# Second layer norm of layer 0 moved from the Activation engine to the Vector engine, with the layer 1 slots of row scaling, combine and expert-input work rearranged

A Trainium2 kernel in raw Bass, reviewed for correctness before it was run.

## The reference

~~~python
import numpy as np
import jax
import jax.numpy as jnp
def _softmax(x, axis=-1):
    return jax.nn.softmax(x, axis=axis)
def _gelu(x):
    return jax.nn.gelu(x, approximate=True)
def _silu(x):
    return jax.nn.silu(x)
def _sigmoid(x):
    return jax.nn.sigmoid(x)
def _layernorm(x, axis=-1, eps=1e-05):
    m = jnp.mean(x, axis=axis, keepdims=True)
    v = jnp.var(x, axis=axis, keepdims=True)
    return (x - m) / jnp.sqrt(v + eps)
def _scatter_add(tgt, idx, src, axis=0):
    return tgt.at[idx].add(src)
def _segment_sum(src, seg, n):
    return jax.ops.segment_sum(src, seg, n)
kernel_name = 'mk_adaln_d2_jaxref_r8_a4f2d6'
def setup_inputs(seed: int=0):
    np.random.seed(seed)
    _w = jnp.asarray
    def _L0_attn_setup():
        import jax, jax.numpy as jnp
        import numpy as np
        D_MODEL = 128
        HEADS = 16
        SCALE = float(np.sqrt(D_MODEL / HEADS))
        key = jax.random.key(seed)
        ks = jax.random.split(key, 5)
        B, S, D = (4, 256, D_MODEL)
        q = jax.random.normal(ks[0], (B, S, D), dtype=jnp.float32)
        init = 0.02
        wq = jax.random.normal(ks[1], (D, D), dtype=jnp.float32) * init
        wk = jax.random.normal(ks[2], (D, D), dtype=jnp.float32) * init
        wv = jax.random.normal(ks[3], (D, D), dtype=jnp.float32) * init
        wo = jax.random.normal(ks[4], (D, D), dtype=jnp.float32) * init
        return {'q': q, 'wq': wq, 'wk': wk, 'wv': wv, 'wo': wo}
    _L0_attn_in = _L0_attn_setup()
    def _L0_ffn_setup():
        import jax, jax.numpy as jnp
        import numpy as np
        from jax import lax
        LOKAL_GRUP = 7
        TOP_K = 2
        EPS = 1e-08
        CACHE_BONUS = 0.1
        def _route(tokens, uzman_embeddings, onbellek_durumu):
            sim = tokens @ uzman_embeddings.T
            _, local_idx = lax.top_k(sim, LOKAL_GRUP)
            t_norm = tokens / (jnp.linalg.norm(tokens, axis=-1, keepdims=True) + EPS)
            e_norm = uzman_embeddings / (jnp.linalg.norm(uzman_embeddings, axis=-1, keepdims=True) + EPS)
            local_embs = e_norm[local_idx]
            scores = jnp.einsum('nld,nd->nl', local_embs, t_norm)
            scores = scores + CACHE_BONUS * onbellek_durumu[local_idx]
            top_scores, top_local = lax.top_k(scores, TOP_K)
            global_idx = jnp.take_along_axis(local_idx, top_local, axis=1)
            weights = jax.nn.softmax(top_scores, axis=-1)
            return (global_idx, lax.stop_gradient(weights))
        key = jax.random.key(seed)
        ks = jax.random.split(key, 6)
        B, S, D, E, H = (2, 256, 128, 8, 512)
        return {'x': jax.random.normal(ks[0], (B, S, D), jnp.float32), 'uzman_embeddings': jax.random.normal(ks[1], (E, D), jnp.float32) * 0.01, 'W1': jax.random.normal(ks[2], (E, D, H), jnp.float32) * 0.02, 'b1': jax.random.normal(ks[3], (E, H), jnp.float32) * 0.02, 'W2': jax.random.normal(ks[4], (E, H, D), jnp.float32) * 0.02, 'b2': jax.random.normal(ks[5], (E, D), jnp.float32) * 0.02, 'onbellek_durumu': jnp.ones((E,), jnp.float32)}
    _L0_ffn_in = _L0_ffn_setup()
    _L0_c = _w((lambda *s: np.random.randn(*s).astype(np.float32) * 0.05)(8, 128))
    _L0_wmod = _w((lambda *s: np.random.randn(*s).astype(np.float32) * 0.05)(128, 6 * 128) * 128 ** (-0.5))
    def _L1_attn_setup():
        import jax, jax.numpy as jnp
        import numpy as np
        DIM = 128
        key = jax.random.key(seed)
        kx, kw = jax.random.split(key)
        x = jax.random.normal(kx, (4, 256, DIM), dtype=jnp.float32)
        W_qkv = jax.random.normal(kw, (3 * DIM, DIM), dtype=jnp.float32) * DIM ** (-0.5)
        return {'x': x, 'W_qkv': W_qkv}
    _L1_attn_in = _L1_attn_setup()
    def _L1_ffn_setup():
        import jax, jax.numpy as jnp
        import numpy as np
        E, D, H = (8, 128, 512)
        B, S = (4, 512)
        TEMPERATURE = 1.0
        key = jax.random.key(seed)
        ks = jax.random.split(key, 7)
        sc = 0.02
        return {'x': jax.random.normal(ks[0], (B, S, D), dtype=jnp.float32), 'W1': jax.random.normal(ks[1], (E, D, H), dtype=jnp.float32) * sc, 'b1': jax.random.normal(ks[2], (E, H), dtype=jnp.float32) * sc, 'W2': jax.random.normal(ks[3], (E, H, D), dtype=jnp.float32) * sc, 'b2': jax.random.normal(ks[4], (E, D), dtype=jnp.float32) * sc, 'Wr': jax.random.normal(ks[5], (D, E), dtype=jnp.float32) * sc, 'br': jax.random.normal(ks[6], (E,), dtype=jnp.float32) * sc}
    _L1_ffn_in = _L1_ffn_setup()
    _L1_c = _w((lambda *s: np.random.randn(*s).astype(np.float32) * 0.05)(8, 128))
    _L1_wmod = _w((lambda *s: np.random.randn(*s).astype(np.float32) * 0.05)(128, 6 * 128) * 128 ** (-0.5))
    _d = {'L0_attn_q': _L0_attn_in['q'], 'L0_attn_wq': _L0_attn_in['wq'], 'L0_attn_wk': _L0_attn_in['wk'], 'L0_attn_wv': _L0_attn_in['wv'], 'L0_attn_wo': _L0_attn_in['wo'], 'L0_ffn_uzman_embeddings': _L0_ffn_in['uzman_embeddings'], 'L0_ffn_W1': _L0_ffn_in['W1'], 'L0_ffn_b1': _L0_ffn_in['b1'], 'L0_ffn_W2': _L0_ffn_in['W2'], 'L0_ffn_b2': _L0_ffn_in['b2'], 'L0_ffn_onbellek_durumu': _L0_ffn_in['onbellek_durumu'], 'L0_c': _L0_c, 'L0_wmod': _L0_wmod, 'L1_attn_W_qkv': _L1_attn_in['W_qkv'], 'L1_ffn_W1': _L1_ffn_in['W1'], 'L1_ffn_b1': _L1_ffn_in['b1'], 'L1_ffn_W2': _L1_ffn_in['W2'], 'L1_ffn_b2': _L1_ffn_in['b2'], 'L1_ffn_Wr': _L1_ffn_in['Wr'], 'L1_ffn_br': _L1_ffn_in['br'], 'L1_c': _L1_c, 'L1_wmod': _L1_wmod}
    _x0 = _d['L0_attn_q']
    _d['L0_attn_q'] = jax.random.normal(jax.random.fold_in(jax.random.key(seed), 1), (8, 512, 128), dtype=_x0.dtype)
    del _x0
    return _d
def reference(L0_attn_q, L0_attn_wq, L0_attn_wk, L0_attn_wv, L0_attn_wo, L0_ffn_uzman_embeddings, L0_ffn_W1, L0_ffn_b1, L0_ffn_W2, L0_ffn_b2, L0_ffn_onbellek_durumu, L0_c, L0_wmod, L1_attn_W_qkv, L1_ffn_W1, L1_ffn_b1, L1_ffn_W2, L1_ffn_b2, L1_ffn_Wr, L1_ffn_br, L1_c, L1_wmod):
    def _L0_attn_ref(q, wq, wk, wv, wo):
        import jax, jax.numpy as jnp
        import numpy as np
        D_MODEL = 128
        HEADS = 16
        SCALE = float(np.sqrt(D_MODEL / HEADS))
        B, S, D = q.shape
        Q = jnp.einsum('bsd,ed->bse', q, wq)
        K = jnp.einsum('bsd,ed->bse', q, wk)
        V = jnp.einsum('bsd,ed->bse', q, wv)
        scores = jnp.einsum('bqe,bke->bqk', Q, K) / SCALE
        attn = jax.nn.softmax(scores, axis=-1)
        out = jnp.einsum('bqk,bke->bqe', attn, V)
        out = jnp.transpose(out, (0, 2, 1)).reshape(B, S, D)
        return jnp.einsum('bsd,ed->bse', out, wo)
    def _L0_ffn_ref(x, uzman_embeddings, W1, b1, W2, b2, onbellek_durumu):
        import jax, jax.numpy as jnp
        import numpy as np
        from jax import lax
        LOKAL_GRUP = 7
        TOP_K = 2
        EPS = 1e-08
        CACHE_BONUS = 0.1
        def _route(tokens, uzman_embeddings, onbellek_durumu):
            sim = tokens @ uzman_embeddings.T
            _, local_idx = lax.top_k(sim, LOKAL_GRUP)
            t_norm = tokens / (jnp.linalg.norm(tokens, axis=-1, keepdims=True) + EPS)
            e_norm = uzman_embeddings / (jnp.linalg.norm(uzman_embeddings, axis=-1, keepdims=True) + EPS)
            local_embs = e_norm[local_idx]
            scores = jnp.einsum('nld,nd->nl', local_embs, t_norm)
            scores = scores + CACHE_BONUS * onbellek_durumu[local_idx]
            top_scores, top_local = lax.top_k(scores, TOP_K)
            global_idx = jnp.take_along_axis(local_idx, top_local, axis=1)
            weights = jax.nn.softmax(top_scores, axis=-1)
            return (global_idx, lax.stop_gradient(weights))
        B, S, D = x.shape
        tokens = x.reshape(-1, D)
        global_idx, weights = _route(tokens, uzman_embeddings, onbellek_durumu)
        h = jnp.einsum('nd,edh->enh', tokens, W1) + b1[:, None, :]
        h = jax.nn.gelu(h, approximate=False)
        out_all = jnp.einsum('enh,ehd->end', h, W2) + b2[:, None, :]
        N = tokens.shape[0]
        out_sel = out_all[global_idx, jnp.arange(N)[:, None]]
        out = jnp.sum(weights[..., None] * out_sel, axis=1)
        return out.reshape(B, S, D)
    def _L1_attn_ref(x, W_qkv):
        import jax, jax.numpy as jnp
        import numpy as np
        DIM = 128
        qkv = jnp.einsum('bnd,ed->bne', x, W_qkv)
        B, N, _ = qkv.shape
        qkv = qkv.reshape(B, N, 3, DIM).transpose(2, 0, 1, 3)
        q, k, v = (qkv[0], qkv[1], qkv[2])
        scale = DIM ** (-0.5)
        attn = jnp.einsum('bnd,bmd->bnm', q * scale, k)
        attn = jax.nn.softmax(attn, axis=-1)
        out = jnp.einsum('bnm,bmd->bnd', attn, v)
        return out
    def _L1_ffn_ref(x, W1, b1, W2, b2, Wr, br):
        import jax, jax.numpy as jnp
        import numpy as np
        E, D, H = (8, 128, 512)
        B, S = (4, 512)
        TEMPERATURE = 1.0
        routing_logits = (x @ Wr + br) / TEMPERATURE
        routing_probs = jax.nn.softmax(routing_logits, axis=-1)
        indices = jnp.argmax(routing_probs, axis=-1)
        out = jnp.zeros_like(x)
        num_experts = W1.shape[0]
        for i in range(num_experts):
            mask = (indices == i).astype(x.dtype)[..., None]
            xi = x * mask
            h = jax.nn.relu(xi @ W1[i] + b1[i])
            out = out + (h @ W2[i] + b2[i])
        return out
    x = L0_attn_q
    mod = (_silu(L0_c) @ L0_wmod).reshape(L0_c.shape[0], 6, 1, -1)
    sa, ca, ga, sb, cb, gb = (mod[:, 0], mod[:, 1], mod[:, 2], mod[:, 3], mod[:, 4], mod[:, 5])
    ga = (2 * (ga >= 0) - 1) * jnp.maximum(jnp.abs(ga), 0.25)
    gb = (2 * (gb >= 0) - 1) * jnp.maximum(jnp.abs(gb), 0.25)
    h = _layernorm(x, axis=-1) * (1 + ca) + sa
    x = x + ga * _L0_attn_ref(h, L0_attn_wq, L0_attn_wk, L0_attn_wv, L0_attn_wo)
    h = _layernorm(x, axis=-1) * (1 + cb) + sb
    x = x + gb * _L0_ffn_ref(h, L0_ffn_uzman_embeddings, L0_ffn_W1, L0_ffn_b1, L0_ffn_W2, L0_ffn_b2, L0_ffn_onbellek_durumu)
    mod = (_silu(L1_c) @ L1_wmod).reshape(L1_c.shape[0], 6, 1, -1)
    sa, ca, ga, sb, cb, gb = (mod[:, 0], mod[:, 1], mod[:, 2], mod[:, 3], mod[:, 4], mod[:, 5])
    ga = (2 * (ga >= 0) - 1) * jnp.maximum(jnp.abs(ga), 0.25)
    gb = (2 * (gb >= 0) - 1) * jnp.maximum(jnp.abs(gb), 0.25)
    h = _layernorm(x, axis=-1) * (1 + ca) + sa
    x = x + ga * _L1_attn_ref(h, L1_attn_W_qkv)
    h = _layernorm(x, axis=-1) * (1 + cb) + sb
    x = x + gb * _L1_ffn_ref(h, L1_ffn_W1, L1_ffn_b1, L1_ffn_W2, L1_ffn_b2, L1_ffn_Wr, L1_ffn_br)
    return x
_drawn_inputs = setup_inputs
def setup_inputs(seed=0):
    import zlib
    import numpy as np
    out = dict(_drawn_inputs(seed))
    spreads = {'L0_ffn_onbellek_durumu': (1.0, 0.6)}
    factors = {'L0_attn_wq': 8.0,
     'L0_attn_wk': 8.0,
     'L0_attn_wv': 8.0,
     'L0_attn_wo': 8.0,
     'L0_ffn_uzman_embeddings': 6.397,
     'L0_ffn_W1': 5.97,
     'L0_ffn_b1': 8.0,
     'L0_ffn_W2': 5.9,
     'L0_ffn_b2': 8.0,
     'L0_c': 5.555,
     'L0_wmod': 5.404,
     'L1_ffn_W1': 3.796,
     'L1_ffn_b1': 8.0,
     'L1_ffn_W2': 3.089,
     'L1_ffn_b2': 3.906,
     'L1_ffn_Wr': 3.449,
     'L1_ffn_br': 8.0}
    for name, (base, spread) in spreads.items():
        noise = np.random.default_rng([zlib.crc32(name.encode()), seed]).standard_normal(out[name].shape)
        drawn = base * np.exp(spread * noise) if base else spread * noise
        out[name] = jnp.asarray(drawn.astype(out[name].dtype))
    for name, factor in factors.items():
        out[name] = (out[name] * factor).astype(out[name].dtype)
    return out
~~~

## The kernel before

This version passed the check below.

Parts that the change does not touch are left out, as marked.

~~~python
from contextlib import ExitStack
import concourse.bass as bass
from concourse import mybir
P = 128
F32 = mybir.dt.float32
BF16 = mybir.dt.bfloat16
I32 = mybir.dt.int32
ALU = mybir.AluOpType
ACT = mybir.ActivationFunctionType
AX = mybir.AxisListType
NB = 8
S = 512
D = 128
J = S // P
E = 8
HID = 512
HC = HID // P
TOPK = [2, 1]
NR = [2 * E, E]
GROUPS = [(3, 5), (4, 4)]
FIRST = [(0, n) for n, _ in GROUPS]
GT = [[J * n for n in group] for group in GROUPS]
NC = [[TOPK[L] * n for n in GT[L]] for L in (0, 1)]
NT = [[c + E for c in NC[L]] for L in (0, 1)]
ALL = [sum(n) for n in NT]
MAX_GT, MAX_NC, MAX_NT = [max(max(a) for a in x) for x in (GT, NC, NT)]
RING = 8
LEAD = [3, 2]
BIAS = 4
ROUTE_AT = [(1, 0), (1, 1), (1, 2), (1, 3), (2, 0), (2, 1), (2, 3)]
SP, PE, Activation, DVE = (mybir.EngineType.SP, mybir.EngineType.PE, mybir.EngineType.Activation, mybir.EngineType.DVE)
LN_EPS = 1e-5
NORM_EPS = 1e-8
CACHE_BONUS = 0.1
BIG = 3.0e38
MAGIC = 0x5F3759DF
def adaln_kernel(nc, L0_attn_q, L0_attn_wq, L0_attn_wk, L0_attn_wv, L0_attn_wo,
# ... lines 38 to 42 left out
    C_D, WMOD_D = [L0_c, L1_c], [L0_wmod, L1_wmod]
    SCALE = [(D / 16) ** -0.5, D ** -0.5]
    xs_d = [nc.dram_tensor(f"xs_scratch{g}", (max(NT[0][g], NT[1][g]) * P, D), F32, kind="Internal").ap() for g in (0, 1)]
    ys_d = [[nc.dram_tensor(f"ys_scratch{L}{g}", (NT[L][g] * P, D), F32, kind="Internal").ap() for g in (0, 1)]
            for L in (0, 1)]
    mod_d = [nc.dram_tensor(f"mod_scratch{L}", (NB, 4 * D), F32, kind="Internal").ap() for L in (0, 1)]
    b2_d = nc.dram_tensor("b2_scratch", (E, D), F32, kind="Internal").ap()
    ctx = ExitStack()
    with ctx:
        def sb(name, shape, dt=F32):
            return ctx.enter_context(nc.sbuf_tensor(name, shape, dt))
        def sem(name):
            return ctx.enter_context(nc.semaphore(name))
        def sem2(name):
            return [sem(f"{name}_{L}") for L in (0, 1)]
        ps_a = ctx.enter_context(nc.psum_tensor("ps_a", [P, 512], F32))
        ps_b = ctx.enter_context(nc.psum_tensor("ps_b", [P, 512], F32))
        ps_s = ctx.enter_context(nc.psum_tensor("ps_s", [P, 2, 512], F32))
        ps_p = ctx.enter_context(nc.psum_tensor("ps_p", [P, 2, 512], F32))
        ps_o = ctx.enter_context(nc.psum_tensor("ps_o", [P, 2, 512], F32))
        X = sb("X", [P, NB * J, D])
# ... lines 64 to 66 left out
        MB = sb("MB", [P, NB, 3, D])
        GBB = [sb(f"GBB_{L}", [P, NB, D]) for L in (0, 1)]
        H = sb("H", [P, NB * J, D])
        Hc = sb("Hc", [P, 2, J, D])
        xn = sb("xn", [P, 2, J, D])
        hT = sb("hT", [P, 2, S])
        gT = sb("gT", [P, 2, S])
        V = sb("V", [P, 2, J, D])
# ... lines 75 to 85 left out
        A = [sb(f"A_{L}", [P, D]) for L in (0, 1)]
        WvT = [sb(f"WvT_{L}", [P, D]) for L in (0, 1)]
        woT = sb("woT", [P, D])
        WG = sb("WG", [P, 2, D])
        RW = [sb(f"RW_{L}", [P, NR[L]]) for L in (0, 1)]
# ... lines 91 to 103 left out
        stats = sb("stats", [P, 2, 2, J, 6])
        mv = sb("mv", [P, 2, NB + 5, J, 2])
        var = sb("var", [P, 3, NB + 5, J])
        rdev = sb("rdev", [P, 3, NB + 5, J])
        newton = sb("newton", [P, 2, 3, J])
        nb = sb("nb", [P, 2, NB + 5, J])
# ... lines 110 to 116 left out
        M = sb("M", [P, E * MAX_NC])
# ... lines 118 to 142 left out
        in_c, in_w = sem2("in_c"), sem2("in_w")
        in_x = [sem(f"in_x_{b}") for b in range(NB)]
        in_moe = sem2("in_moe")
        consts = sem("consts")
        s_act, s_pe, s_dve = sem("setup_act"), sem("setup_pe"), sem("setup_dve")
        rows_ready = sem("rows_ready")
        mod_out, mod_in = sem2("mod_out"), sem2("mod_in")
        b2_out, b2_in = sem("b2_out"), sem("b2_in")
        xs_zero = sem("xs_zero")
        chain = sem("dve_chain")
        pool_chain = sem("pool_chain")
        ln1_ready = sem2("ln1_ready")
        xn_ready = sem2("xn_ready")
        xn_chain = sem2("xn_chain")
        h_tr = sem2("h_tr")
        hT_ready = sem2("hT_ready")
        g_mm = sem2("g_mm")
        gT_ready = sem2("gT_ready")
        v_mm = sem2("v_mm")
        v_ready = sem2("v_ready")
        s_mm = sem2("s_mm")
        negm_ready = sem2("negm_ready")
        exp_done = sem2("exp_done")
        rinv_ready = sem2("rinv_ready")
        pt_mm = sem2("pt_mm")
        pt_ready = sem2("pt_ready")
        pv_mm = sem2("pv_mm")
        o_done = sem2("o_done")
        wg_ready = sem2("wg_ready")
        y_mm = sem("y_mm")
        y_add = sem("y_add")
        ln2_ready = sem2("ln2_ready")
        hn_ready = sem2("hn_ready")
        hc_ready = sem2("hc_ready")
        hkeep = [[sem(f"hkeep_{L}_{u}") for u in (0, 1)] for L in (0, 1)]
        p_tr = sem2("p_tr")
        hT2_ready = sem2("hT2_ready")
        r_mm = sem2("r_mm")
        r_ready = sem2("r_ready")
        sq_ready = sem("sq_ready")
        weights_ready = sem("weights_ready")
        m_ready, rank_mm, rank_read, route_done = sem("m_ready"), sem("rank_mm"), sem("rank_read"), sem("route_done")
        gap_ready, gap_exp = sem("gap_ready"), sem("gap_exp")
        scat = [[sem(f"scat_{L}_{g}") for g in (0, 1)] for L in (0, 1)]
        ld = [[sem(f"ld_{L}_{h}") for h in (0, 1)] for L in (0, 1)]
        w1_in = [[sem(f"w1_in_{L}_{r}") for r in range(4)] for L in (0, 1)]
        st = [[sem(f"st_{L}_{h}") for h in (0, 1)] for L in (0, 1)]
        xt_mm = sem2("xt_mm")
        xT_ready = sem2("xT_ready")
        up_mm = sem2("up_mm")
        hTm_ready = sem2("hTm_ready")
        dn_mm = sem2("dn_mm")
        y_ready = sem2("y_ready")
        gat_end = [sem(f"gat_end_{c}") for c in range(GT[1][1])]
        gat = [sem(f"gat_{r}") for r in range(RING)]
        scaled = sem("scaled")
        rows_used = sem2("rows_used")
        comb_done = sem2("comb_done")
        stored = sem("stored")
        paced = {
            "pe": h_tr + g_mm + v_mm + s_mm + pt_mm + pv_mm + [y_mm] + p_tr + r_mm + xt_mm + up_mm + dn_mm,
            "act": hT_ready + gT_ready + v_ready + [sq_ready] + exp_done + pt_ready + [o_done[0]] + hT2_ready + xT_ready + hTm_ready,
            "dve": ln1_ready + negm_ready + rinv_ready + [o_done[1], y_add] + hc_ready + r_ready
                   + y_ready + comb_done,
            "pool": xn_ready + wg_ready,
        }
        def gathered(L, t):
            uses = t // RING + 1
            return 32 * uses if L == 0 else 32 * (NB * J // RING) + 16 * uses
        def upto(n):
            return min(n, NB)
        def experts(engine, q):
            return nc.values_load_multi_w_load_instructions(
                eid[0:1, bass.ds(q * 4, 4)], engines=[engine], min_val=0, max_val=E - 1,
                skip_runtime_bounds_check_because="it counts experts up to E - 1")[1]
# ... lines 218 to 222 left out
        def _(sp):
            for L in (0, 1):
                for u in (0, 1):
                    sp.sem_inc(hkeep[L][u], 16)
                for h in (0, 1):
                    sp.sem_inc(st[L][h], 16)
            def load_batch(b):
                sp.dma_start(X[:, b * J:(b + 1) * J, :], L0_attn_q[b].rearrange("(p j) d -> p j d", j=J)).then_inc(in_x[b], 16)
            def load_mods(L):
                sp.dma_start(MB[:, :, :, :].rearrange("p b m d -> p b (m d)"),
                             mod_d[L][:, 0:3 * D].partition_broadcast(P)).then_inc(mod_in[L], 16)
                sp.dma_start(GBB[L][:, :, :], mod_d[L][:, 3 * D:4 * D].partition_broadcast(P)).then_inc(mod_in[L], 16)
# ... lines 235 to 279 left out
            def rows(scratch, t):
                return scratch[bass.ds(t * P, 2 * P), :].rearrange("(k p) d -> p k d", p=P)
            def fetch(L, g, q, g_a=0, g_b=0, stores=2, first=False):
                e = experts(SP, q)
# ... lines 284 to 293 left out
            def keep(L, q):
                sp.wait_ge(hc_ready[L], BIAS + q + 1)
                sp.dma_start(H[:, q * J:(q + 1) * J, :], Hc[:, q % 2, :, :]).then_inc(hkeep[L][q % 2], 16)
            sp.wait_ge(xs_zero, 32)
            for L in (0, 1):
                for q in range(NB - 1):
                    keep(L, q)
                NG, NQ = NT[L][0] // 4, ALL[L] // 4
# ... lines 302 to 334 left out
        def _(pe):
# ... lines 336 to 382 left out
            def head_v(L, b):
                pe.wait_ge(hT_ready[L], BIAS + b + 1)
                pe.wait_ge(hT2_ready[L], BIAS + b - 2)
                if L == 1:
                    pe.wait_ge(wg_ready[1], BIAS + b + 1)
                w = WvT[0][:, :] if L == 0 else WG[:, b % 2, :]
                for j in range(J):
                    last = mm(ps_a[:, j * P:(j + 1) * P], hT[:, b % 2, j * P:(j + 1) * P], w, start=True, stop=True)
# ... lines 391 to 420 left out
            def post_tr(L, q):
                pe.wait_ge(hc_ready[L], BIAS + q + 1)
                pe.wait_ge(v_ready[L], BIAS + upto(q + 3))
                pe.wait_ge(hT_ready[L], BIAS + upto(q + 4))
                for j in range(J):
                    last = tr(ps_a[:, j * P:(j + 1) * P], Hc[:, q % 2, j, :], ident[:, :])
                last.then_inc(p_tr[L], 1)
            def router(L, q):
                pe.wait_ge(hT2_ready[L], BIAS + q + 1)
# ... lines 430 to 436 left out
            def ranks(L, g):
                n = E * NC[L][g]
                pe.wait_ge(m_ready, 2 * L + g + 1)
                if g == 0:
                    pe.wait_ge(r_ready[L], BIAS + FIRST[L][1] + 1)
                    before, total = ps_b[:, 0:n], ps_b[:, n:2 * n]
                else:
# ... lines 444 to 507 left out
            for L in (0, 1):
                NG, NQ = NT[L][0] // 4, ALL[L] // 4
# ... lines 510 to 557 left out
        def _(pool):
# ... lines 559 to 578 left out
            for L in (0, 1):
# ... lines 580 to 582 left out
                last.then_inc(consts, 1)
            def normalise(L, b):
                u = b % 2
                pool.wait_ge(ln1_ready[L], BIAS + b + 1)
                pool.wait_ge(h_tr[L], BIAS + b - 1)
                def wide(stat):
                    return stat.unsqueeze(2).to_broadcast([P, J, D])
                g.tensor_tensor(xn[:, u, :, :], X[:, b * J:(b + 1) * J, :], wide(rdev[:, 1, b + 3 - LEAD[L], :]), ALU.mult).then_inc(xn_chain[L], 1)
                pool.wait_ge(xn_chain[L], b + 1)
                g.tensor_tensor(xn[:, u, :, :], xn[:, u, :, :], wide(nb[:, 1, b + 3 - LEAD[L], :]), ALU.add).then_inc(xn_ready[L], 1)
            def scale_weights(L, b):
                pool.wait_ge([y_mm, v_mm[1]][L], BIAS + b - 1)
                g.tensor_tensor(WG[:, b % 2, :], [woT, WvT[1]][L][:, :], MB[:, b, 0, :], ALU.mult).then_inc(wg_ready[L], 1)
            def scatter(L, grp):
                pool.wait_ge(route_done, 2 * L + grp + 1)
                for u in (0, 1):
                    pool.wait_ge(hkeep[L][u], 16 + 16 * ((FIRST[L][grp] + GROUPS[L][grp] + 1 - u) // 2))
                if L == 0 and grp == 0:
                    pool.wait_ge(xs_zero, 32)
                for c in range(NC[L][grp]):
                    g.indirect_dma_start(out=xs_d[grp], out_offset=bass.IndirectOffsetOnAxis(ap=slot[:, grp, c:c + 1], axis=0),
                                         in_=H[:, FIRST[L][grp] * J + c % GT[L][grp], :], in_offset=None).then_inc(scat[L][grp], 16)
            def gather(L, t):
                grp = int(t >= GT[L][0])
                if t >= RING:
                    pool.wait_ge(rows_used[L], (t - RING) // J + 1)
                for k in range(TOPK[L]):
                    c = t - FIRST[L][grp] * J + k * GT[L][grp]
                    g.indirect_dma_start(out=yg[:, t % RING, k, :], out_offset=None, in_=ys_d[L][grp],
                                         in_offset=bass.IndirectOffsetOnAxis(ap=slot[:, grp, c:c + 1], axis=0)).then_inc(gat[t % RING], 16)
# ... lines 613 to 615 left out
            pool.wait_ge(in_x[0], 16)
            normalise(0, 0)
            normalise(0, 1)
            for L in (0, 1):
                if L == 1:
                    normalise(1, 0)
                    normalise(1, 1)
                    pool.wait_ge(mod_in[1], 32)
                    scale_weights(1, 0)
# ... lines 625 to 628 left out
                for b in range(NB):
                    left = range(NB * J)[GT[0][0] + b * J + J:][:J] if L == 1 else ()
                    for t in left[:2]:
                        gather(0, t)
                    if b + 2 < NB:
                        normalise(L, b + 2)
                    if L == 0 and b == 0:
                        pool.wait_ge(mod_in[0], 32)
# ... lines 637 to 643 left out
                    for t in left[2:]:
                        gather(0, t)
                    if b == FIRST[L][1] + 2:
                        scatter(L, 0)
                scatter(L, 1)
# ... lines 649 to 657 left out
        def _(act):
            bias(act, "act")
            fn = nc.scalar.activation
            def evac(out_, in_):
                return fn(out_, in_, ACT.Copy)
            def setup(L):
                act.wait_ge(in_c[L], 16)
                fn(silu_c[:, 0, :], crow[:, 0, :], ACT.Exp, scale=-1.0).then_inc(s_act, 1)
            def head_h(L, b):
                act.wait_ge(h_tr[L], BIAS + b + 1)
                src = ps_a[:, :].rearrange("p (j t) -> p j t", j=J)
                dst = hT[:, b % 2, :].rearrange("p (t j) -> p j t", j=J) if L == 0 else hT[:, b % 2, :].rearrange("p (j t) -> p j t", j=J)
                fn(dst, src, ACT.Identity, bias=saT[L][:, b:b + 1], scale=caT[L][:, b:b + 1]).then_inc(hT_ready[L], 1)
            def head_g(L, b):
# ... lines 672 to 676 left out
            def exps(L, n):
                act.wait_ge(negm_ready[L], BIAS + n + 1)
                act.wait_ge(pt_mm[L], BIAS + n - 1)
                k = n % 8
                fn(prob[:, n % 2, :], ps_s[:, n % 2, :], ACT.Exp, bias=negm[:, k:k + 1],
                   accum_out=rowsum[:, k:k + 1]).then_inc(exp_done[L], 1)
            def prob_out(L, n):
                act.wait_ge(pt_mm[L], BIAS + n + 1)
                act.wait_ge(pv_mm[L], BIAS + n - 1)
                evac(probT[:, n % 2, :, :], ps_p[:, n % 2, :].rearrange("p (c q) -> p c q", c=J)).then_inc(pt_ready[L], 1)
            def attn_out(n):
                act.wait_ge(pv_mm[0], BIAS + n + 1)
                act.wait_ge(rinv_ready[0], BIAS + n + 1)
                if n % J == 0:
                    act.wait_ge(y_mm, BIAS + n // J)
                k = n % 8
                fn(On[:, n % J, :], ps_o[:, n % 2, 0:D], ACT.Copy, scale=rinv[:, k:k + 1]).then_inc(o_done[0], 1)
            def post(L, q):
                act.wait_ge(p_tr[L], BIAS + q + 1)
                act.wait_ge(r_mm[L], BIAS + q)
                evac(hT2[:, :], ps_a[:, :]).then_inc(hT2_ready[L], 1)
            def normalise(L, q):
                act.wait_ge(ln2_ready[L], q + 1)
                act.wait_ge(p_tr[L], BIAS + q - 1)
                if q >= 2:
                    act.wait_ge(hkeep[L][q % 2], 16 + 16 * (q // 2))
                for j in range(J):
                    last = fn(Hc[:, q % 2, j, :], X[:, q * J + j, :], ACT.Identity,
                              bias=nb[:, 0, q + 4, j:j + 1], scale=rdev[:, 0, q + 4, j:j + 1])
                last.then_inc(hn_ready[L], 1)
            def scale_rows(b):
                if b >= 1:
                    act.wait_ge(rows_used[0], b)
                    act.wait_ge(comb_done[0], BIAS + b)
                else:
                    act.wait_ge(weights_ready, 1)
                if b == FIRST[0][1]:
                    act.wait_ge(weights_ready, 2)
                for j in range(J):
                    t = b * J + j
                    act.wait_ge(gat[t % RING], gathered(0, t))
                    last = fn(acc[:, j, :], yg[:, t % RING, 0, :], ACT.Copy, scale=weight[:, 0, t:t + 1])
                last.then_inc(scaled, 1)
            def squares(q):
                act.wait_ge(hc_ready[0], BIAS + q + 1)
                for j in range(J):
                    last = fn(sq[:, j, :], Hc[:, q % 2, j, :], ACT.Square, accum_out=var[:, 2, q + 5, j:j + 1])
                last.then_inc(sq_ready, 1)
            def body(L, b):
                for j in range(J):
                    n = 4 * b + j
                    prob_out(L, n)
                    if L == 0 and b == FIRST[0][1] + 2 and j == 0:
                        top2_exp(0)
                    if j == 0 and b >= 2:
                        post(L, b - 2)
                    if n + 2 < NB * J:
                        exps(L, n + 2)
                    if j == 0 and b + 1 < NB:
                        head_g(L, b + 1)
                    if L == 0 and j == 0 and b >= 2:
                        squares(b - 2)
                    if L == 0 and n >= 1:
                        attn_out(n - 1)
                    if j == 1 and b + 1 < NB:
                        head_v(L, b + 1)
                    if b >= 1 and j == 3 - L:
                        normalise(L, b - 1)
                    if L == 1 and j == 2 and b + FIRST[0][1] < NB:
                        scale_rows(b + FIRST[0][1])
                    if j == 3 and b + 2 < NB:
                        head_h(L, b + 2)
            def x_out(L, q, r):
                act.wait_ge(xt_mm[L], BIAS + q * 4 + (r + 1))
                act.wait_ge(up_mm[L], BIAS + q * 4 + (r - 1))
                evac(xT[:, r % 2, :], ps_a[:, 0:P]).then_inc(xT_ready[L], 1)
            def hidden(L, q, r, e):
                act.wait_ge(up_mm[L], BIAS + q * 4 + (r + 1))
                act.wait_ge(dn_mm[L], BIAS + q * 4 + (r - 1))
                for c in range(HC):
                    last = fn(hTm[:, r % 2, c, :], ps_s[:, r % 2, c * P:(c + 1) * P], ACT.Gelu if L == 0 else ACT.Relu,
                              bias=b1T[L][:, bass.ds(e * HC + c, 1)])
                last.then_inc(hTm_ready[L], 1)
            def quad(L, q, between=(), last=False):
                e = experts(Activation, q)
                for r in range(4):
                    hidden(L, q, r, e[r])
                    if not (last and r >= 2):
                        x_out(L, q + (r + 2) // 4, (r + 2) % 4)
                    if r < len(between):
                        between[r]()
                    if last and L == 0 and r == 2:
# ... lines 769 to 773 left out
                act.wait_ge(gap_ready, g + 1)
                n = GT[0][g]
                fn(row[:, 5, 0:n], row[:, 4, 0:n], ACT.Exp).then_inc(gap_exp, 1)
            setup(0)
            for L in (0, 1):
                if L == 0:
                    act.wait_ge(s_dve, 3)
                    head_h(0, 0)
                    head_g(0, 0)
                head_v(L, 0)
                exps(L, 0)
                exps(L, 1)
                head_h(L, 1)
                for b in range(NB):
                    body(L, b)
                if L == 0:
                    attn_out(NB * J - 1)
                post(L, NB - 2)
                if L == 0:
                    squares(NB - 2)
                    setup(1)
                normalise(L, NB - 1)
                act.wait_ge(route_done, 2 * L + 1)
                x_out(L, 0, 0)
                x_out(L, 0, 1)
                quad(L, 0)
                post(L, NB - 1)
                if L == 0:
                    squares(NB - 1)
                quad(L, 1)
                quad(L, 2, [lambda: top2_exp(1)] if L == 0 else ())
                NG, NQ = NT[L][0] // 4, ALL[L] // 4
                with act.Fori(3, NG, 1) as q:
                    quad(L, q)
                act.wait_ge(route_done, 2 * L + 2)
                if L == 0:
                    CQ = NQ - 2 * GROUPS[0][0] - 1
                    with act.Fori(NG, CQ, 1) as q:
                        quad(0, q)
                    for b in range(GROUPS[0][0]):
                        quad(0, CQ + b, [lambda: scale_rows(b)])
                with act.Fori(CQ + GROUPS[0][0] if L == 0 else NG, NQ - 1, 1) as q:
                    quad(L, q)
                quad(L, NQ - 1, last=True)
        @block.vector
        def _(dve):
# ... lines 820 to 826 left out
            def rsqrt(x, y, t, out_, step):
                step(v.tensor_scalar(y.bitcast(I32), x.bitcast(I32), -0.5, float(MAGIC), ALU.mult, ALU.add))
                for k in range(3):
                    step(v.tensor_tensor(t, y, y, ALU.mult))
                    step(v.scalar_tensor_tensor(t, t, -0.5, x, ALU.mult, ALU.mult))
                    step(v.scalar_tensor_tensor(out_ if k == 2 else y, t, 1.5, y, ALU.add, ALU.mult))
            def silu(L):
                dve.wait_ge(s_act, L + 1)
# ... lines 835 to 846 left out
            def mod_rows(L, half):
# ... lines 848 to 860 left out
                if half == 0:
                    link(last)
                else:
                    last.then_inc(rows_ready, 1)
                    dve.wait_ge(rows_ready, L + 1)
# ... lines 866 to 874 left out
            def rest_out(L):
                dve.wait_ge(s_pe, 4 * L + 4)
                k = 2 * D + E * HC
                if L == 0:
                    v.tensor_copy(woT[:, :], ps_p[:, 1, 3 * D:4 * D])
                    v.tensor_copy(RW[0][:, :], ps_p[:, 1, k:k + 2 * E])
                else:
                    v.tensor_scalar(relu_b1[:, :], ps_p[:, 1, 2 * D:k], 0.0, None, ALU.max)
                v.tensor_copy(b1T[L][:, :], ps_p[:, 1, 2 * D:k]).then_inc(s_dve, 1 + L)
            def constant_columns():
# ... lines 885 to 887 left out
                link(v.tensor_reduce(rcol[:, 1, 0:1], rcol[:, 2, :], AX.X, ALU.add))
                v.tensor_tensor(rcol[:, 3, :], rcol[:, 1, 0:1].to_broadcast([P, E]), rcol[:, 0, :], ALU.subtract).then_inc(s_dve, 1)
            def constant_rows():
                dve.wait_ge(s_pe, 10)
                v.tensor_copy(rrow[:, :], ps_b[0:E, D:2 * D]).then_inc(rows_ready, 1)
            def tile(ap, n):
                return ap[:, bass.ds(n, 1), :].rearrange("p a d -> p (a d)")
            def mean_var(kind, b, body):
                for j in range(J):
                    last = v.bn_stats(stats[:, kind, body % 2, j, :], X[:, b * J + j, :])
                link(last)
                for j in range(J):
                    last = v.bn_aggr(mv[:, kind, body + 3, j, :], stats[:, kind, body % 2, j, :])
                link(last)
            def ln1_stats(L, b):
                if L == 0:
                    dve.wait_ge(in_x[b], 16)
                else:
                    dve.wait_ge(comb_done[0], BIAS + b + 1)
                mean_var(1, b, b - LEAD[L])
            def ln2_stats(L, q):
                dve.wait_ge(*((y_add, BIAS + q + 1) if L == 0 else (o_done[1], BIAS + 4 * q + 4)))
                mean_var(0, q, q + 1)
            def deviations(L, body, ln2, ln1, norm):
                c = body + 3
                for kind, there in ((0, ln2), (1, ln1)):
                    if there:
                        link(v.tensor_scalar(var[:, kind, c, :], mv[:, kind, c, :, 1], LN_EPS, None, ALU.add))
                if norm:
                    dve.wait_ge(sq_ready, BIAS + body - 1)
                kinds = slice([k for k in (0, 1, 2) if (ln2, ln1, norm)[k]][0], 3 if norm else 2 if ln1 else 1)
                rsqrt(var[:, kinds, c, :], newton[:, 0, kinds, :], newton[:, 1, kinds, :], rdev[:, kinds, c, :], link)
                for kind, there, ready in ((0, ln2, ln2_ready), (1, ln1, ln1_ready)):
                    if there:
                        v.scalar_tensor_tensor(nb[:, kind, c, :], mv[:, kind, c, :, 0], -1.0, rdev[:, kind, c, :],
                                               ALU.mult, ALU.mult).then_inc(ready[L], 1)
            def ln1(L, b):
                ln1_stats(L, b)
                deviations(L, b - LEAD[L], False, True, False)
            def moe_input(L, q):
                if L == 0 and q == 0:
                    dve.wait_ge(mod_in[0], 32)
                u = q % 2
                dve.wait_ge(hn_ready[L], q + 1)
                h = Hc[:, u, :, :]
                link(v.tensor_tensor(h, h, MB[:, q, 1, :].unsqueeze(1).to_broadcast([P, J, D]), ALU.mult))
                v.tensor_tensor(h, h, MB[:, q, 2, :].unsqueeze(1).to_broadcast([P, J, D]), ALU.add).then_inc(hc_ready[L], 1)
            def row_max(L, n):
                dve.wait_ge(s_mm[L], BIAS + n + 1)
                k = n % 8
                v.tensor_reduce(negm[:, k:k + 1], ps_s[:, n % 2, :], AX.X, ALU.max, negate=True).then_inc(negm_ready[L], 1)
            def row_scale(L, n):
                dve.wait_ge(exp_done[L], BIAS + n + 1)
                k = n % 8
                v.reciprocal(rinv[:, k:k + 1], rowsum[:, k:k + 1]).then_inc(rinv_ready[L], 1)
            def attn_out(n):
                dve.wait_ge(pv_mm[1], BIAS + n + 1)
                dve.wait_ge(rinv_ready[1], BIAS + n + 1)
                k = n % 8
                v.scalar_tensor_tensor(X[:, n, :], ps_o[:, n % 2, 0:D], rinv[:, k:k + 1], X[:, n, :],
                                       ALU.mult, ALU.add).then_inc(o_done[1], 1)
            def y_out(b):
                dve.wait_ge(y_mm, BIAS + b + 1)
                xb = X[:, b * J:(b + 1) * J, :]
                v.tensor_tensor(xb, ps_b[:, :].rearrange("p (j d) -> p j d", j=J), xb, ALU.add).then_inc(y_add, 1)
# ... lines 953 to 956 left out
            def combine(L, b, part):
                T = slice(b * J, (b + 1) * J)
# ... lines 959 to 966 left out
                elif part == 0:
                    for j in range(J):
                        dve.wait_ge(gat[(b * J + j) % RING], gathered(1, b * J + j))
                    v.tensor_tensor(acc[:, :, :], yg[:, ring, 0, :], gb, ALU.mult).then_inc(rows_used[1], 1)
                else:
                    dve.wait_ge(rows_used[L], b + 1)
                    if L == 0:
                        link(v.tensor_tensor(acc[:, :, :], acc[:, :, :], gb, ALU.mult))
                    v.tensor_tensor(X[:, T, :], X[:, T, :], acc[:, :, :], ALU.add).then_inc(comb_done[L], 1)
            def route(L, g, part):
                n, C = GT[L][g], NC[L][g]
                N = E * C
                T = slice(FIRST[L][g] * J, FIRST[L][g] * J + n)
                done = FIRST[L][g] + GROUPS[L][g]
                three = [P, n, E]
                Mv = M[:, 0:N].rearrange("p (e c) -> p c e", e=E)
                sc, tmp = score[:, 0:n, :], rtmp[:, 0:n, :]
                def r_(k):
                    return row[:, k, 0:n]
                def over_e(x):
                    return x.unsqueeze(2).to_broadcast(three)
                def over_t(x):
                    return x.unsqueeze(1).to_broadcast(three)
                def best(k, to):
                    link(v.tensor_reduce(r_(to), sc, AX.X, ALU.max))
# ... lines 992 to 995 left out
                if part == 0 and L == 0:
                    deviations(0, done + 1, False, False, True)
                    cols = slice(FIRST[0][g] + 5, done + 5)
                    ss, rs = [x[:, 2, cols, :].rearrange("p b j -> p (b j)") for x in (var, rdev)]
                    link(v.tensor_tensor(r_(3), ss, rs, ALU.mult))
                    link(v.tensor_scalar(r_(3), r_(3), NORM_EPS, None, ALU.add))
# ... lines 1002 to 1018 left out
                elif part == 3:
                    if L == 0:
                        link(v.scalar_tensor_tensor(sc, Mv[:, 0:n, :], -BIG, sc, ALU.mult, ALU.add))
                        best(1, 3)
                        v.tensor_tensor(r_(4), r_(3), r_(2), ALU.subtract).then_inc(gap_ready, 1)
                    v.tensor_copy(Mb[:, 0:N], M[:, 0:N]).then_inc(m_ready, 1)
                elif part == 4:
                    dve.wait_ge(rank_mm, 2 * L + g + 1)
                    before, total = (ps_b[:, 0:N], ps_b[:, N:2 * N]) if g == 0 else (ps_p[:, 0, 0:N], ps_p[:, 1, 0:N])
                    link(v.tensor_copy(tot[:, 0:N], total))
                    link(v.tensor_tensor_scan(cum[:, 0:N], run[L][g][:, :], tot[:, 0:N], 0.0, ALU.mult, ALU.add))
                    link(v.tensor_tensor(tot[:, 0:N], cum[:, 0:N], tot[:, 0:N], ALU.subtract))
                    v.tensor_tensor(tot[:, 0:N], tot[:, 0:N], before, ALU.add).then_inc(rank_read, 1)
                    dve.wait_ge(rank_read, 2 * L + g + 1)
                elif part == 5:
# ... lines 1034 to 1038 left out
                    link(v.tensor_tensor_scan(exs[:, 1, :], onesf[:, :], exs[:, 0, :], 0.0, ALU.mult, ALU.add))
                    link(v.tensor_tensor(exs[:, 2, :], exs[:, 1, :], exs[:, 0, :], ALU.subtract))
                    link(v.tensor_scalar(exs[:, 2, :], exs[:, 2, :], float(P), None, ALU.mult))
                    tv = tot[:, 0:N].rearrange("p (e c) -> p e c", e=E)
# ... lines 1043 to 1057 left out
                        v.tensor_tensor(weight[:, 1, T], weight[:, 0, T], r_(5), ALU.mult).then_inc(weights_ready, 1)
            def body(L, b):
                after = 1 - L
                for j in range(J):
                    n = 4 * b + j
                    row_scale(L, n)
                    if n + 2 < NB * J:
                        row_max(L, n + 2)
                    if L == 1 and n >= 1:
                        attn_out(n - 1)
                    if j == 0 and b >= 2:
                        router_out(L, b - 2)
                    with_ln1 = b + LEAD[L] < NB and (L == 0 or b + LEAD[1] >= FIRST[0][1])
                    if j == 0 and with_ln1:
                        ln1_stats(L, b + LEAD[L])
                    if j == after and b >= 1:
                        if L == 0:
                            y_out(b - 1)
                        ln2_stats(L, b - 1)
                    if j == after + 1 and (b >= 1 or with_ln1):
                        deviations(L, b, b >= 1, with_ln1, L == 0 and b >= 2)
                    if j == after + 2 and b >= 1:
                        moe_input(L, b - 1)
                    for part, at in enumerate(ROUTE_AT):
                        if (b - FIRST[L][1], j) == at:
                            route(L, 0, part)
                    if L == 1 and j >= 2 and b + FIRST[0][1] < NB:
                        combine(0, b + FIRST[0][1], j - 2)
            def expert_out(L, q, r, e):
                dve.wait_ge(dn_mm[L], BIAS + q * 4 + (r + 1))
                if r % 2 == 0:
                    dve.wait_ge(st[L][r // 2], 16 + q * 16)
                v.tensor_tensor(yt[:, r, :], ps_o[:, r % 2, 0:D], tile(B2[L], e), ALU.add).then_inc(y_ready[L], 1)
            def quad(L, q, between=()):
                e = experts(DVE, q)
                for r in range(4):
                    expert_out(L, q, r, e[r])
                    if r < len(between):
                        between[r]()
            link(v.memset(var[:, :, :, :], 1.0))
            silu(0)
            ln1(0, 0)
            products_out(0)
            mod_columns(0)
            ln1(0, 1)
            expert_norms()
            rest_out(0)
            for L in (0, 1):
                NQ = ALL[L] // 4
                CQ = NQ - GROUPS[L][0] - 1 if L == 1 else NQ - 2 * GROUPS[0][0] - 1
                row_max(L, 0)
                row_max(L, 1)
                if L == 0:
                    mod_rows(0, 0)
                    mod_rows(0, 1)
                    ln1(0, 2)
                for b in range(NB):
                    body(L, b)
# ... lines 1116 to 1121 left out
                deviations(L, NB, True, False, L == 0)
                moe_input(L, NB - 1)
                dve.wait_ge(in_moe[L], 16 * in_moe_all[L])
                if L == 1:
# ... lines 1126 to 1139 left out
                for b in range(GROUPS[L][0]):
                    quad(L, CQ + b, [lambda: None, lambda: combine(L, b, 0), lambda: combine(L, b, 1)])
                if L == 0:
                    with dve.Fori(CQ + GROUPS[0][0], NQ - GROUPS[0][0], 1) as q:
# ... lines 1144 to 1147 left out
                    dve.wait_ge(mod_in[1], 32)
                else:
                    quad(1, NQ - 1)
            for c in range(GT[1][1]):
                b, t = FIRST[1][1] + c // J, FIRST[1][1] * J + c
                dve.wait_ge(gat_end[c], 16)
                link(v.tensor_tensor(H[:, c, :], H[:, c, :], GBB[1][:, b, :], ALU.mult))
# ... lines 1155 to 1157 left out
_INS = ['L0_attn_q', 'L0_attn_wq', 'L0_attn_wk', 'L0_attn_wv', 'L0_attn_wo', 'L0_ffn_uzman_embeddings', 'L0_ffn_W1',
        'L0_ffn_b1', 'L0_ffn_W2', 'L0_ffn_b2', 'L0_ffn_onbellek_durumu', 'L0_c', 'L0_wmod', 'L1_attn_W_qkv', 'L1_ffn_W1',
        'L1_ffn_b1', 'L1_ffn_W2', 'L1_ffn_b2', 'L1_ffn_Wr', 'L1_ffn_br', 'L1_c', 'L1_wmod']
_OUTS = [((8, 512, 128), 'float32')]
def kernel(**inputs):
# ... lines 1163 to 1168 left out
    for name in _INS:
        a = _np.ascontiguousarray(inputs[name])
        arrays[f"in_{name}_dram"] = a
        args.append(nc.dram_tensor(f"in_{name}_dram", a.shape, _mybir.dt.from_np(a.dtype), kind="ExternalInput").ap())
    for i, (shape, dtype) in enumerate(_OUTS):
        dt = _mybir.dt.from_np(_np.dtype(dtype))
        args.append(nc.dram_tensor(f"out_{i}_dram", shape, dt, kind="ExternalOutput").ap())
    adaln_kernel(nc, *args)
    r = _run(nc, [arrays], core_ids=[0])
    return r.results[0]["out_0_dram"]
~~~

## The change

The change takes load off the Activation engine. In layer 0 the post-attention normalisation and its modulation are fused into two Vector passes per tile: subtract the mean and multiply by the modulation row, then multiply by the inverse deviation and add the shift. The Activation `normalise` stays only for layer 1, so `ln2_ready` and `hn_ready` become single semaphores. In layer 1, `scale_rows` and `combine` run ahead of the normalisation and `moe_input`, so that neither engine waits long for the other.

~~~diff
--- before.py
+++ after.py
@@ -170,10 +170,10 @@
         o_done = sem2("o_done")
         wg_ready = sem2("wg_ready")
         y_mm = sem("y_mm")
         y_add = sem("y_add")
-        ln2_ready = sem2("ln2_ready")
-        hn_ready = sem2("hn_ready")
+        ln2_ready = sem("ln2_ready")
+        hn_ready = sem("hn_ready")
         hc_ready = sem2("hc_ready")
         hkeep = [[sem(f"hkeep_{L}_{u}") for u in (0, 1)] for L in (0, 1)]
         p_tr = sem2("p_tr")
         hT2_ready = sem2("hT2_ready")
@@ -694,17 +694,16 @@
             def post(L, q):
                 act.wait_ge(p_tr[L], BIAS + q + 1)
                 act.wait_ge(r_mm[L], BIAS + q)
                 evac(hT2[:, :], ps_a[:, :]).then_inc(hT2_ready[L], 1)
-            def normalise(L, q):
-                act.wait_ge(ln2_ready[L], q + 1)
-                act.wait_ge(p_tr[L], BIAS + q - 1)
-                if q >= 2:
-                    act.wait_ge(hkeep[L][q % 2], 16 + 16 * (q // 2))
+            def normalise(q):
+                act.wait_ge(ln2_ready, q + 1)
+                act.wait_ge(p_tr[1], BIAS + q - 1)
+                act.wait_ge(hkeep[1][q % 2], 16 + 16 * (q // 2))
                 for j in range(J):
                     last = fn(Hc[:, q % 2, j, :], X[:, q * J + j, :], ACT.Identity,
                               bias=nb[:, 0, q + 4, j:j + 1], scale=rdev[:, 0, q + 4, j:j + 1])
-                last.then_inc(hn_ready[L], 1)
+                last.then_inc(hn_ready, 1)
             def scale_rows(b):
                 if b >= 1:
                     act.wait_ge(rows_used[0], b)
                     act.wait_ge(comb_done[0], BIAS + b)
@@ -739,12 +738,12 @@
                     if L == 0 and n >= 1:
                         attn_out(n - 1)
                     if j == 1 and b + 1 < NB:
                         head_v(L, b + 1)
-                    if b >= 1 and j == 3 - L:
-                        normalise(L, b - 1)
-                    if L == 1 and j == 2 and b + FIRST[0][1] < NB:
+                    if L == 1 and j == 1 and b + FIRST[0][1] < NB:
                         scale_rows(b + FIRST[0][1])
+                    if L == 1 and j == 2 and b >= 1:
+                        normalise(b - 1)
                     if j == 3 and b + 2 < NB:
                         head_h(L, b + 2)
             def x_out(L, q, r):
                 act.wait_ge(xt_mm[L], BIAS + q * 4 + (r + 1))
@@ -791,9 +790,10 @@
                 post(L, NB - 2)
                 if L == 0:
                     squares(NB - 2)
                     setup(1)
-                normalise(L, NB - 1)
+                else:
+                    normalise(NB - 1)
                 act.wait_ge(route_done, 2 * L + 1)
                 x_out(L, 0, 0)
                 x_out(L, 0, 1)
                 quad(L, 0)
@@ -916,20 +916,33 @@
                 if norm:
                     dve.wait_ge(sq_ready, BIAS + body - 1)
                 kinds = slice([k for k in (0, 1, 2) if (ln2, ln1, norm)[k]][0], 3 if norm else 2 if ln1 else 1)
                 rsqrt(var[:, kinds, c, :], newton[:, 0, kinds, :], newton[:, 1, kinds, :], rdev[:, kinds, c, :], link)
-                for kind, there, ready in ((0, ln2, ln2_ready), (1, ln1, ln1_ready)):
+                for kind, there, ready in ((0, ln2 and L == 1, ln2_ready), (1, ln1, ln1_ready[L])):
                     if there:
                         v.scalar_tensor_tensor(nb[:, kind, c, :], mv[:, kind, c, :, 0], -1.0, rdev[:, kind, c, :],
-                                               ALU.mult, ALU.mult).then_inc(ready[L], 1)
+                                               ALU.mult, ALU.mult).then_inc(ready, 1)
             def ln1(L, b):
                 ln1_stats(L, b)
                 deviations(L, b - LEAD[L], False, True, False)
             def moe_input(L, q):
                 if L == 0 and q == 0:
                     dve.wait_ge(mod_in[0], 32)
                 u = q % 2
-                dve.wait_ge(hn_ready[L], q + 1)
+                if L == 0:
+                    dve.wait_ge(p_tr[0], BIAS + q - 1)
+                    dve.wait_ge(sq_ready, BIAS + q - 1)
+                    dve.wait_ge(hkeep[0][u], 16 + 16 * (q // 2))
+                    for j in range(J):
+                        last = v.scalar_tensor_tensor(Hc[:, u, j, :], X[:, q * J + j, :], mv[:, 0, q + 4, j, 0:1], MB[:, q, 1, :],
+                                                      ALU.subtract, ALU.mult)
+                    link(last)
+                    for j in range(J):
+                        last = v.scalar_tensor_tensor(Hc[:, u, j, :], Hc[:, u, j, :], rdev[:, 0, q + 4, j:j + 1], MB[:, q, 2, :],
+                                                      ALU.mult, ALU.add)
+                    last.then_inc(hc_ready[0], 1)
+                    return
+                dve.wait_ge(hn_ready, q + 1)
                 h = Hc[:, u, :, :]
                 link(v.tensor_tensor(h, h, MB[:, q, 1, :].unsqueeze(1).to_broadcast([P, J, D]), ALU.mult))
                 v.tensor_tensor(h, h, MB[:, q, 2, :].unsqueeze(1).to_broadcast([P, J, D]), ALU.add).then_inc(hc_ready[L], 1)
             def row_max(L, n):
@@ -1075,15 +1088,17 @@
                             y_out(b - 1)
                         ln2_stats(L, b - 1)
                     if j == after + 1 and (b >= 1 or with_ln1):
                         deviations(L, b, b >= 1, with_ln1, L == 0 and b >= 2)
-                    if j == after + 2 and b >= 1:
-                        moe_input(L, b - 1)
+                    if L == 1 and j >= 2 and b + FIRST[0][1] < NB:
+                        combine(0, b + FIRST[0][1], j - 2)
+                    if L == 1 and j == 3 and b >= 1:
+                        moe_input(1, b - 1)
+                    if L == 0 and j == 3 and b >= 1:
+                        moe_input(0, b - 1)
                     for part, at in enumerate(ROUTE_AT):
                         if (b - FIRST[L][1], j) == at:
                             route(L, 0, part)
-                    if L == 1 and j >= 2 and b + FIRST[0][1] < NB:
-                        combine(0, b + FIRST[0][1], j - 2)
             def expert_out(L, q, r, e):
                 dve.wait_ge(dn_mm[L], BIAS + q * 4 + (r + 1))
                 if r % 2 == 0:
                     dve.wait_ge(st[L][r // 2], 16 + q * 16)
~~~

## The check

The check is the build for the chip, then a run in the instruction-level simulator with its race detector on. The run must end, and the outputs must be finite and agree with the reference within bounds. The ways it can end:

A. it passes
B. a data race: two accesses to the same memory (SBUF, PSUM or DRAM) that nothing orders, a PSUM bank conflict among them
C. a semaphore race: a wait that different increments can meet, or an increment or clear that is not ordered with a wait and can change what the wait sees
D. deadlock or hang: instructions wait on each other for ever, whether the build finds the cycle, the simulator stops, or the run times out
E. NaN or inf turns up in an output or on the way
F. wrong values: finite, but they differ from the reference by more than the check allows
G. a read of memory that was never written or still holds another tile's data, or an access out of bounds
H. the build refuses the kernel: no space, an operand or instruction that the hardware rules do not allow, or a check of the builder such as low-precision accumulation
I. the chip stops the program with an error

## The review, before the run

**Hc in layer 0.** The Vector engine now writes `Hc[:, u]` directly, so it must wait for the three readers of tile q-2.
- PE transposes: `p_tr[0] >= BIAS + q - 1` means transposes 0..q-2 are finished.
- Activation squares: `sq_ready >= BIAS + q - 1` means squares 0..q-2 are finished.
- The keep DMA: `hkeep[0][u] >= 16 + 16 * (q // 2)`. For q=2 this is 32, the initial 16 plus keep 0. For q=7 it is 64, the initial 16 plus keeps 1, 3 and 5.

For q=0 and 1 the hkeep value is 16, which `sp.sem_inc(hkeep[L][u], 16)` supplies. No keep DMA can add to it earlier, because each keep waits on `hc_ready`. The other two waits are 3 and 4, covered by the bias of 4.

**Reads in the new passes.** X is complete through the `y_add` wait in `ln2_stats`. `mv` and `rdev` are closed by `link`, and their index `q+4` equals `body+3` with body = q+1. MB is waited for at q=0. The first pass is linked before the second reads Hc. The Vector page of the Trainium skill says program order alone does not make such a read safe; `link(last)` supplies the wait. `hc_ready` sits on the last instruction.

**Counts.** `ln2_ready` rises only under `ln2 and L == 1`: bodies 1..7 plus the tail, 8 in all. `hn_ready` rises 8 times, and the waits are q+1. Layer 0 no longer writes `nb[:, 0]`, and nothing there reads it.

**Order that used to come through hn_ready and ln2_ready.**
- `post_tr(0, 6)` overwrites `ps_a` after `post(0, 5)` reads it. `deviations(0, 7)` waits for squares(5), which Activation issues after `post(0, 5)`, so `hc_ready` still carries the order.
- `post_tr(0, 7)` is covered the same way: `deviations(0, 8)` waits for squares(6), issued after `post(0, 6)`.
- Activation used to learn of `y_out(6)` through `normalise(0, 6)`. `attn_out(31)` waits for `rinv_ready` of row 31, issued in body 7 at j=3, after `y_out(6)` at j=1. The order of `y_mm(7)` over `ps_b` survives.
- `rinv` slot reuse is ordered by `exp_done(n)`, which follows Activation's `attn_out(n-4)`; the ring is 8 deep.

**Cycles in layer 1.** `scale_rows(b+3)` at j=1 needs combine b+2, finished in Vector body b-1. It also needs the gathers of batch b+3, issued in Pool body b-1, the last two behind `normalise(1, b+1)`. For b >= 2 that needs ln1 from Vector body b-1, j=1; for b=1 it comes from layer 0's expert quads. For b=0, batch 3 must be gathered before the loop, since `left` starts at tile 16. Vector `combine(.., 0)` at j=2 waits for `scaled` from Activation j=1. `moe_input(1, b-1)` at j=3 waits for `normalise(b-1)` from Activation j=2, which waits for `ln2_ready` from Vector j=1. No edge points backwards.

**Route.** Layer 1 route parts run at b=5 and 6, while combines stop at b=4. The swap of the two cannot mix their buffers.

**Hc in layer 1.** `normalise` now always waits for `hkeep[1]`; for q<2 that is the initial 16. The old layer 0 contents were copied out before `scatter(0, 1)`, whose rows feed the rest of layer 0.

**Least trusted place.** `moe_input(1, b-1)` now follows `attn_out(4b+2)` and `row_max(4b+5)`, so PE must issue those products before `post_tr(1, b-1)`. Its body is not shown. `post_tr` already waits for `hT_ready` of b+2, and in layer 0 that evacuation follows Activation's `attn_out(4b+2)`. A PE order shared by both layers is therefore safe.

**Numerics.** `((x - mean) * m) * rdev + s` in fp32 equals the old form up to rounding. The operands `[P, D]`, `[P, 1]`, `[P, D]` match existing calls. A near-tie in routing could flip one token, but that is unlikely.

A 88%, B 4%, C 1%, D 4%, E 0.3%, F 1.5%, G 0.4%, H 0.6%, I 0.2%

Forecast: A

## The result

The version passed the check.

## Why

The run passed, so the counts, orders and values held in that run. The code gives the reasons below. None of the slips was tried; each is not run.

**Hc written by the Vector engine.** Slot `q % 2` has three readers of tile q-2: the PE transposes, the Activation squares and the keep DMA. The new `moe_input` waits for each before writing.
- `dve.wait_ge(p_tr[0], BIAS + q - 1)` covers transposes 0..q-2.
- `dve.wait_ge(sq_ready, BIAS + q - 1)` covers squares 0..q-2.
- `dve.wait_ge(hkeep[0][u], 16 + 16 * (q // 2))` covers the copy: at q=2 the value is 32, the initial 16 and keep 0. At q=7 it is 64, the initial 16 and keeps 1, 3 and 5.

Without the last wait, the first pass could overwrite a tile the DMA is still copying to H.

**The two passes.** The second reads Hc that the first wrote on the same engine. `link(last)` stands between them, and `hc_ready[0]` is raised by the last instruction of the second. Without the link, the read would have no wait before it.

**Single semaphores.** `ln2_ready` now serves layer 1 alone because of `(0, ln2 and L == 1, ln2_ready)`. Layer 1 raises it in bodies 1 to 7 and in the tail: 8 times for waits of 1 to 8. Had `and L == 1` been missing, layer 0 would have left it at 8. Every layer 1 `normalise` would then pass that wait at once, and those of tiles 6 and 7 could read old `nb` and `rdev`. `hn_ready` is raised only by layer 1's `normalise`. Neither semaphore is in `paced`, and neither wait adds BIAS.

**Orders that the old handshake carried.** Activation's `normalise` used to place `post(0, q-1)` before `hc_ready` of tile q. Now `dve.wait_ge(sq_ready, BIAS + body - 1)` in `deviations` does it. Body 7 needs squares(5), which follows `post(0, 5)` on Activation, so `post_tr(0, 6)` cannot overwrite `ps_a` too early. The tail does the same for tile 7 through squares(6). For `ps_b`, `attn_out(31)` waits for `rinv_ready` of row 31, which the Vector engine issues after `y_out(6)`.

**Layer 1 slots.** In body b, Activation runs `scale_rows(b+3)` at j=1; it needs the combine of batch b+2, done in Vector body b-1, or for b=0 in layer 0's expert quads. `combine` part 0 at j=2 takes those scaled rows. `moe_input(1, b-1)` at j=3 needs `normalise(b-1)` at Activation's j=2, which needs `ln2_ready` from Vector j=1. Each edge points to an earlier step.

**The later moe_input.** `hc_ready[1]` for tile b-1 now follows `attn_out(4b+2)` and, for b up to 6, `row_max(4b+5)` on the Vector engine; body 7 has no such row. The old layer 0 gave the same order in every body: its `moe_input` ran at j=3 after the same `row_max`. It also waited for Activation's `normalise`, which followed `attn_out(4b+2)`. A PE order common to both layers therefore already tolerated it.

**What stays open.** That PE order is inferred from the older passing version and this pass, not traced line by line. One run also does not show how close any routing score comes to a tie under the new rounding.

## On a chip

A simulator pass does not show whether the move saves time: the SBUF page of the Trainium skill says a Vector instruction with two SBUF inputs contends with a GpSimd instruction that reads SBUF, and each new pass has two such inputs while Pool runs its own work. Whether scores near a routing tie choose the same expert with the chip's own rounding is also open; nothing shown measures that.

## The review in hindsight

The forecast of A was right. The deciding step was to list what `hn_ready` and `ln2_ready` had ordered beyond their own data, and to find a replacement for each: `sq_ready` in `deviations` for `ps_a`, and `rinv_ready` for `ps_b`. The count of 8 against waits of q+1 closed the merged semaphores.

The main flaw is in the place named as least trusted. The review wrote "`post_tr` already waits for `hT_ready` of b+2, and in layer 0 that evacuation follows Activation's `attn_out(4b+2)`." The wait is `BIAS + upto(q + 4)`, and `upto` stops at 8. With q = b-1 the argument holds for b up to 5. For b = 6 and 7 it names only batch 7, which was evacuated in body 5, so the last two trips were not covered.

The review also named `row_max(4b+5)` and gave no reason for it. The old layer 0 closes both, on the same assumption of a shared PE order. There `moe_input` ran at j=3, after `row_max(4b+5)` where that row exists (b up to 6), and waited for `normalise`, which came after `attn_out(4b+2)` on Activation, in every body from 1 to 7.

## What to carry to other kernels

When a step moves from one engine to another, list every order the old handshake carried, including orders on buffers that the step never touched, and find the wait that carries each one now. When a per-layer semaphore becomes a single one, check that no other layer still increments it, and count increments against waits from zero. Where a wait is clamped by a helper such as `upto`, test the argument on the last trips. The Vector page of the Trainium skill adds that program order on the engine does not by itself make it safe for a second pass to read what the first wrote, so look for a wait between them.
